# A change to a kernel

A Trainium2 kernel in raw Bass. Each change is traced through the code before it is run; then its result is given, and at the end why.

## The inputs

The reference program's inputs, by name, type and shape:

~~~text
L0_attn_x: float32 [2, 2048, 256]
L0_attn_Wq: float32 [256, 256]
L0_attn_bq: float32 [256]
L0_attn_Wk: float32 [256, 256]
L0_attn_bk: float32 [256]
L0_attn_Wv: float32 [256, 256]
L0_attn_bv: float32 [256]
L0_attn_Wo: float32 [256, 256]
L0_attn_bo: float32 [256]
L0_ffn_w1: float32 [8, 256, 128]
L0_ffn_b1: float32 [8, 128]
L0_ffn_w2: float32 [8, 128, 256]
L0_ffn_b2: float32 [8, 256]
L0_ffn_centroids: float32 [8, 256]
L0_ffn_w_route: float32 [8, 256]
L0_c: float32 [2, 256]
L0_wmod: float32 [256, 1536]
~~~

## The kernel

This version passes the check below. Parts that the changes do not touch are left out, as marked.

~~~python
import math
import concourse.bass as bass
from concourse import mybir
from contextlib import ExitStack
F32 = mybir.dt.float32
F32R = mybir.dt.float32r
ALU = mybir.AluOpType
ACT = mybir.ActivationFunctionType
AXX = mybir.AxisListType.X
P = 128
LN_EPS = 1e-5
DEN_EPS = 1e-6
NORM_EPS2 = 1e-24
GATE_MIN = 0.25
class Unit:
    def __init__(self, it, h, n_units, per_batch):
        self.it, self.h, self.n_units, self.per_batch = it, h, n_units, per_batch
    def plus(self, d):
        k = self.h + d
        return Unit(self.it + k // 2 if k // 2 else self.it, k % 2, self.n_units, self.per_batch)
    def __bool__(self):
        return not isinstance(self.it, int) or 0 <= 2 * self.it + self.h < self.n_units
    def nth(self, i):
        return isinstance(self.it, int) and 2 * self.it + self.h == i
    def count(self, n=1, c=0):
        return self.it * (2 * n) + (self.h * n + c)
    def tile(self, t):
        return self.it * 4 + (2 * self.h + t)
    def batch(self):
        return self.it // (self.per_batch // 2)
def wait(eng, sem, value):
    if isinstance(value, int) and value <= 0:
# ... lines 33 to 39 stand in the diff
    NE, _, HID = w1.shape
    NC = E // P
    NT = S // P
    NU = NT // 2
    UPB = NU // B
    D = 16
    NH = E // D
    assert NC == 2 and HID == P and NE == 8 and B == 2 and UPB % 2 == 0 and NU >= 8
    NP = NE // 2
    ctx = ExitStack()
    with ctx:
        def sb(name, shape, dt=F32):
            return ctx.enter_context(nc.sbuf_tensor(name, shape, dt))
        def sem(name):
            return ctx.enter_context(nc.semaphore(name))
        def unit(u):
            return Unit(u // 2, u % 2, NU, UPB)
        def pipeline(eng, step, start, loop_from, loop_to, stop=NU):
            for u in range(start, loop_from):
                step(unit(u))
            with eng.Fori(loop_from // 2, loop_to // 2) as it:
                for h in range(2):
                    step(Unit(it, h, NU, UPB))
            for u in range(loop_to, stop):
                step(unit(u))
        x_sb = sb("x_sb", [P, NT, E])
        q_sb = sb("q_sb", [P, NT, E])
        ident = sb("ident", [P, P])
        ones_r = sb("ones_r", [P, P], F32R)
        ones_f = ones_r[:, :].bitcast(F32)
# ... lines 70 to 75 left out
        c_den = sb("c_den", [P, NC, B])
        c_rec = sb("c_rec", [P, NC, B])
        c_silu = sb("c_silu", [P, NC, B])
# ... lines 79 to 82 left out
        mod_col = sb("mod_col", [P, 4, B])
        mod_row = sb("mod_row", [P, B, 4, E])
# ... lines 85 to 87 left out
        wqkv_raw = q_sb[:, 0:NC * 3, :].rearrange("p (c k) e -> p c (k e)", c=NC)
        m_hi = sb("m_hi", [P, B, NC, E], F32R)
        m_lo = sb("m_lo", [P, B, NC, E], F32R)
        qz_hi = sb("qz_hi", [P, NC, E], F32R)
        qz_lo = sb("qz_lo", [P, NC, E], F32R)
        hid = sb("hid", [P, 2, 2, 2 * P])
        hid_g = sb("hid_g", [P, 2, 2, 2 * P])
# ... lines 95 to 114 stand in the diff
        w_hi = sb("w_hi", [P, 2 * NE, E], F32R)
# ... lines 116 to 125 stand in the diff
        stats = sb("stats", [P, 2, 2, 6])
        mv = sb("mv", [P, 2, 2, 2])
# ... lines 128 to 133 left out
        tr_hi = sb("tr_hi", [P, 2, NC, 2 * P], F32R)
        tr_lo = sb("tr_lo", [P, 2, NC, 2 * P], F32R)
        e_sb = sb("e_sb", [P, 2, 2 * E])
        sel_f = e_sb[:, :, :].rearrange("p t (e q) -> p (t e) q", q=P)
        k_sb = sb("k_sb", [P, 2, 2, E])
# ... lines 139 to 145 stand in the diff
        den = sb("den", [P, 2, NH])
        den_e = sb("den_e", [P, 2, NH])
# ... lines 148 to 156 left out
        g_exp = sb("g_exp", [P, 2, NE])
        g_sel = sb("g_sel", [P, 2, NE])
# ... lines 159 to 165 stand in the diff
        d_c = sem("d_c"); d_wmod = [sem(f"d_wmod{k}") for k in range(3)]; d_qkv = sem("d_qkv"); d_wo = sem("d_wo")
        d_w = sem("d_w"); d_small = sem("d_small")
        x_in = [sem(f"x_in{h}") for h in range(2)]
        y_out = [sem(f"y_out{h}") for h in range(2)]
        const_step = sem("const_step"); const_ready = sem("const_ready")
        c_exp_ready = sem("c_exp_ready"); silu_step = sem("silu_step"); c_rep_ready = sem("c_rep_ready")
# ... lines 172 to 181 stand in the diff
        a_qk = sem("a_qk"); a_v = sem("a_v"); a_exp = sem("a_exp"); a_vs = sem("a_vs"); a_neg = sem("a_neg")
        a_fm = sem("a_fm"); a_ks = sem("a_ks"); a_kst = sem("a_kst"); a_kv = sem("a_kv"); a_acc = sem("a_acc")
        acc_zero = sem("acc_zero")
        f_ksum = sem("f_ksum"); f_ksrow = sem("f_ksrow"); f_step = sem("f_step"); f_kvm = sem("f_kvm")
        f_m = sem("f_m"); f_m_read = sem("f_m_read"); f_ready = sem("f_ready")
        o_prod = sem("o_prod"); o_den = sem("o_den"); o_z = sem("o_z"); o_qz = sem("o_qz"); o_tp = sem("o_tp")
        o_hi = sem("o_hi"); o_lo = sem("o_lo"); o_y = sem("o_y"); o_x1 = sem("o_x1")
        e_st = sem("e_st"); e_stats = sem("e_stats"); e_rstd = sem("e_rstd"); e_xc = sem("e_xc")
        e_h = sem("e_h"); e_sq = sem("e_sq"); e_n2 = sem("e_n2"); e_rn = sem("e_rn")
        e_tp = sem("e_tp"); e_hi = sem("e_hi"); e_lo = sem("e_lo")
        e_route = sem("e_route"); e_lgs = sem("e_lgs"); e_lgT = sem("e_lgT"); e_gstep = sem("e_gstep")
        e_shift = sem("e_shift"); e_gexp = sem("e_gexp"); e_gnat = sem("e_gnat"); e_gTp = sem("e_gTp")
        e_gT = sem("e_gT")
        e_f1 = sem("e_f1"); e_gb = sem("e_gb"); e_gelu = sem("e_gelu"); e_mul = sem("e_mul")
        e_hhi = sem("e_hhi"); e_hlo = sem("e_hlo"); e_f2 = sem("e_f2"); e_yg = sem("e_yg"); e_y = sem("e_y")
        met_v = sem("met_v"); met_g = sem("met_g"); met_t = sem("met_t")
        def wait_alone(eng, met, on, value):
            wait(eng, on, value)
            if not isinstance(value, int):
                eng.sem_inc(met, 1)
        block = ctx.enter_context(nc.Block())
        @block.sync
        def _(sp):
            def load_x(it, h):
                t = it * 4 + 2 * h
                wait(sp, x_in[h], it * 16)
                sp.dma_start(x_sb[:, bass.ds(t, 2), :], x_tiles[:, bass.ds(t, 2), :]).then_inc(x_in[h], 16)
# ... lines 209 to 215 stand in the diff
            for to, of in small:
                sp.dma_start(to, of).then_inc(d_small, 16)
# ... lines 218 to 227 left out
            def store(u):
                wait(sp, e_y, u.count(1, 1))
                sp.dma_start(out_tiles[:, bass.ds(u.tile(0), 2), :],
                             x_sb[:, bass.ds(u.tile(0), 2), :]).then_inc(y_out[u.h], 16)
            pipeline(sp, store, 0, 2, NU - 2)
# ... lines 233 to 235 left out
        def _(pool):
            gp = nc.gpsimd
            gp.memset(ident[:, :], 0.0).then_inc(const_step, 1)
            gp.memset(sel_f[:, :, :], 0.0).then_inc(const_step, 1)
            gp.memset(head_mask[:, :], 1.0).then_inc(const_step, 1)
# ... lines 241 to 253 left out
            gp.affine_select(out=heads, in_=heads, compare_op=ALU.is_ge, fill=0.0,
                             base=D - 1, pattern=[[D, P // D], [0, D]], channel_multiplier=-1)\
              .then_inc(const_ready, 1)
            gp.memset(k_sum[:, :, :], 0.0).then_inc(a_kst, 1)
            def rstd_a(u):
                h = u.h
                wait(pool, a_stats, u.count(1, 1))
                wait(pool, a_xn, u.count(1, -1))
                gp.tensor_tensor(rstd[:, h, :], var_eps[:, h, :], minus_half[:, 0:2], ALU.pow).then_inc(a_pow, 1)
                wait(pool, a_pow, u.count(1, 1))
                gp.tensor_tensor(neg_mr[:, h, :], neg_mean[:, h, :], rstd[:, h, :], ALU.mult).then_inc(a_rstd, 1)
            def split_lo(u):
# ... lines 266 to 268 left out
                gp.tensor_tensor(tr_lo[:, h, :, :], tr_f[:, h, :, :], tr_hi[:, h, :, :].bitcast(F32), ALU.subtract)\
                  .then_inc(a_lo, 1)
            def add_ksum(u):
                b = u.batch()
                for t in range(2):
                    wait(pool, a_fm, u.count(2, t + 1))
# ... lines 275 to 280 stand in the diff
                if u.plus(1):
# ... lines 282 to 287 stand in the diff
            split_lo(u0)
            def make_prod(u):
                if u.nth(0):
                    pool.wait_ge(f_ksrow, 1)
                if u.nth(5):
                    pool.wait_ge(f_ksrow, B)
                wait_alone(pool, met_g, o_z, u.count(1, 0))
                gp.tensor_tensor(prod[:, :, :], q_sb[:, bass.ds(u.tile(0), 2), :],
                                 ksum_row[:, bass.ds(u.batch(), 1), :].to_broadcast([P, 2, E]),
                                 ALU.mult).then_inc(o_prod, 1)
            def make_qz(u):
                wait(pool, o_z, u.count(1, 1))
                wait_alone(pool, met_g, o_tp, u.count(1, 0))
                q4 = q_sb[:, bass.ds(u.tile(0), 2), :].rearrange("p t (h d) -> p (t h) d", d=D)
                n4 = qz[:, :, :].rearrange("p t (h d) -> p (t h) d", d=D)
                z4 = z[:, :, :].rearrange("p t (h o) -> p (t h) o", o=1).to_broadcast([P, 2 * NH, D])
                gp.tensor_tensor(n4, q4, z4, ALU.mult).then_inc(o_qz, 1)
            def rstd_e(u):
                wait(pool, e_stats, u.count(1, 1))
                wait(pool, e_h, u.count(1, -1))
                if u.nth(0):
                    pool.wait_ge(a_xn, NU)
                gp.tensor_tensor(rstd[:, u.h, :], var_eps[:, u.h, :], minus_half[:, 0:2], ALU.pow)\
                  .then_inc(e_rstd, 1)
            def norm_e(u):
                wait(pool, e_n2, u.count(1, 1))
                wait(pool, e_gnat, u.count(1, -1))
                gp.tensor_tensor(h_rn[:, u.h, :], h_n2c[:, u.h, :], minus_half[:, 0:2], ALU.pow)\
                  .then_inc(e_rn, 1)
            def lo_e(u, p):
                s = p % 2
                wait(pool, e_hhi, u.count(NP, p + 1))
                wait(pool, e_f2, u.count(NP, p - 1))
                gp.tensor_tensor(hid_lo[:, s, :, :], hid_g[:, s, :, :], hid_hi[:, s, :, :].bitcast(F32),
                                 ALU.subtract).then_inc(e_hlo, 1)
            def exp_gates(u):
                wait_alone(pool, met_g, e_shift, u.count(1, 1))
                gp.tensor_tensor(g_exp[:, :, :].rearrange("p t e -> p (t e)"), euler[:, :],
                                 shifted[:, :, :].rearrange("p t e -> p (t e)"), ALU.pow).then_inc(e_gexp, 1)
            def add_experts(u):
                wait_alone(pool, met_g, e_yg, u.count(1, 1))
                xt = x_sb[:, bass.ds(u.tile(0), 2), :]
                gp.tensor_tensor(xt, xt, y_g[:, :, :], ALU.add).then_inc(e_y, 1)
            def step_e(u):
                if u.plus(4):
                    make_prod(u.plus(4))
                if u.plus(1):
                    norm_e(u.plus(1))
                if u:
                    lo_e(u, 0)
                if u.plus(-1):
                    add_experts(u.plus(-1))
                if u:
# ... lines 341 to 350 stand in the diff
                    rstd_e(u.plus(3))
            pipeline(gp, step_a, 0, 2, NU - 4, NU - 2)
            make_prod(u0)
            step_a(unit(NU - 2))
            make_qz(u0)
            make_prod(unit(1))
            make_qz(unit(1))
            step_a(unit(NU - 1))
            add_ksum(unit(NU - 1))
            rstd_e(u0)
# ... lines 361 to 367 stand in the diff
            ac = nc.scalar
            wmod_chunks = wmod.rearrange("(c p) n -> p c n", p=P)
# ... lines 370 to 374 left out
            ac.activation(c_exp[:, :, :], c_sb[:, :, :], ACT.Exp, scale=-1.0).then_inc(c_exp_ready, 1)
            def normalise(u):
                wait(act, a_rstd, u.count(1, 1))
                wait(act, a_tp, u.count(1, -1))
                for t in range(2):
                    last = ac.activation(nat[:, u.h, t, :], x_sb[:, u.tile(t), :], ACT.Identity,
                                         bias=neg_mr[:, u.h, t:t + 1], scale=rstd[:, u.h, t:t + 1])
                last.then_inc(a_xn, 1)
# ... lines 383 to 391 left out
            def negative_part(u, t):
                wait(act, a_qk, u.count(2, t + 1))
                if u.nth(0):
                    act.wait_ge(sel_ready, 1)
                ac.activation(e_sb[:, t, :], bank[2 + t][:, :], ACT.Relu, scale=-1.0).then_inc(a_neg, 1)
            def exp_qk(u, t):
                wait(act, a_neg, u.count(2, t + 1))
                ac.activation(e_sb[:, t, :], e_sb[:, t, :], ACT.Exp, scale=-1.0).then_inc(a_exp, 1)
# ... lines 400 to 419 left out
            def hi_o(u):
                wait(act, o_tp, u.count(1, 1))
                wait(act, o_y, u.count(2, 0))
                ac.activation(qz_hi[:, :, :].rearrange("p c n -> p (c n)"), bank[0][:, :], ACT.Copy).then_inc(o_hi, 1)
            def square(u):
                wait(act, e_h, u.count(1, 1))
                wait(act, e_n2, u.count(1, -1))
                for t in range(2):
                    wait(act, e_sq, u.count(2, t))
                    ac.activation(sq[:, :], nat[:, u.h, t, :], ACT.Square,
                                  accum_out=h_n2[:, u.h, t:t + 1]).then_inc(e_sq, 1)
            def hi_e(u):
                wait(act, e_tp, u.count(1, 1))
                wait(act, e_f1, u.count(NP, -NP))
                ac.activation(tr_hi[:, u.h, :, :].rearrange("p c n -> p (c n)"), bank[0][:, :], ACT.Copy)\
# ... lines 435 to 445 stand in the diff
                wait(act, e_mul, u.count(NP, p - 1))
                for j in range(2):
                    e = 2 * p + j
                    last = ac.activation(hid[:, s, j, :], bank[2 + s][:, 2 * P * j:2 * P * (j + 1)], ACT.Gelu,
                                         bias=b1_sb[:, e:e + 1])
                last.then_inc(e_gelu, 1)
            def hi_hid(u, p):
# ... lines 453 to 455 left out
                ac.activation(hid_hi[:, s, :, :].rearrange("p j n -> p (j n)"),
                              hid_g[:, s, :, :].rearrange("p j n -> p (j n)"), ACT.Copy).then_inc(e_hhi, 1)
            def step_e(u):
                n = u.plus(1)
                if u:
                    gelu(u, 0)
                if u.plus(3):
                    hi_o(u.plus(3))
                if u:
                    hi_hid(u, 0)
                if n:
                    keep_logits(n)
                if u:
                    gelu(u, 1)
                    hi_hid(u, 1)
                    gelu(u, 2)
                    hi_hid(u, 2)
                if u.plus(2):
                    square(u.plus(2))
                if u:
                    gelu(u, 3)
                if u.plus(2):
                    hi_e(u.plus(2))
                if u:
                    hi_hid(u, 3)
                if n:
                    keep_gates(n)
# ... lines 483 to 487 left out
        def _(pe):
            te = nc.tensor
            def mm3(out_ap, l_hi, l_lo, r_hi, r_lo, start, stop):
                te.matmul(out_ap, l_hi, r_hi, start=start, stop=False)
                te.matmul(out_ap, l_hi, r_lo, start=False, stop=False)
                return te.matmul(out_ap, l_lo, r_hi, start=False, stop=stop)
# ... lines 494 to 500 left out
            def tp_a(u):
                wait(pe, a_xn, u.count(1, 1))
                wait(pe, a_hf, u.count(1, -1))
                transposes(nat[:, u.h, :, :], bank[u.h]).then_inc(a_tp, 1)
            def qk(u, t):
# ... lines 506 to 508 left out
                tok = slice(t * P, (t + 1) * P)
# ... lines 510 to 515 left out
            def v(u):
                h = u.h
                wait(pe, a_vs, u.count(1, -1))
                for t in range(2):
                    tok = slice(t * P, (t + 1) * P)
# ... lines 521 to 524 left out
            def kv(u):
# ... lines 526 to 529 left out
                if u.nth(0):
                    pe.wait_ge(modrow_step, MODROW_STEPS * B)
                for c in range(NC):
                    f = slice(c * P, (c + 1) * P)
                    for t in range(2):
                        last = te.matmul(bank[6 + h][:, f], v_sb[:, h, t, f], k_sb[:, h, t, f],
# ... lines 536 to 545 left out
            u0 = unit(0)
            pe.wait_ge(const_ready, 1)
            tp_a(u0)
            pe.wait_ge(d_wmod[0], 16)
            pe.wait_ge(c_rep_ready, 1)
            for k in range(4):
# ... lines 552 to 558 stand in the diff
                    pe.wait_ge(d_wmod[1 + k], 16)
                    for c in range(NC):
                        last = te.matmul(bank[6 + k][:, :], c_rep[:, c, b, :],
# ... lines 562 to 569 left out
            pipeline(te, step_a, 1, 2, NU - 4, NU - 3)
            def sum_k(b, to):
                pe.wait_ge(a_kst, 2 * UPB * (b + 1) + 1)
                te.matmul(to, ones_f, k_sum[:, b, :], start=True, stop=True).then_inc(f_ksum, 1)
            def make_m(b, to):
                pe.wait_ge(f_kvm, b + 1)
# ... lines 576 to 584 stand in the diff
            make_m(0, bank[1])
            def tp_o(u):
# ... lines 587 to 590 left out
            def attend(u, t):
                b = u.batch()
# ... lines 593 to 602 stand in the diff
                if u.plus(1):
                    wait(pe, o_x1, u.count(1, 2))
                transposes(nat[:, u.h, :, :], bank[0]).then_inc(e_tp, 1)
            def route(u):
                h = u.h
# ... lines 608 to 626 stand in the diff
                wait(pe, e_gelu, u.count(NP, p - 1))
                for j in range(2):
                    e = 2 * p + j
                    to = bank[2 + s][:, 2 * P * j:2 * P * (j + 1)]
                    for c in range(NC):
                        last = mm3(to, w1_hi[:, c, e, :], w1_lo[:, c, e, :], tr_hi[:, h, c, :], tr_lo[:, h, c, :],
                                   c == 0, c == NC - 1)
                last.then_inc(e_f1, 1)
            def spread_gates(u, p):
                s = p % 2
                if p == 0:
                    wait(pe, e_gT, u.count(1, 1))
                wait(pe, e_mul, u.count(NP, p - 1))
                for j in range(2):
                    last = te.matmul(bank[4 + s][:, 2 * P * j:2 * P * (j + 1)], sel[:, 2 * p + j, :], gT[:, u.h, :],
                                     start=True, stop=True)
                last.then_inc(e_gb, 1)
# ... lines 644 to 657 stand in the diff
                                   w2_lo[:, e, :], False, p == NP - 1 and j == 1)
                last.then_inc(e_f2, 1)
            def step_e(u):
                n = u.plus(1)
                if u:
                    first(u, 0)
                    spread_gates(u, 0)
                if u.plus(3):
                    tp_o(u.plus(3))
                if n:
                    route(n)
                if u.plus(-1):
                    second(u.plus(-1), 3)
                if u:
                    first(u, 1)
                    spread_gates(u, 1)
                if n:
                    tp_logits(n)
                if u:
                    second(u, 0)
                if u.plus(3):
                    attend(u.plus(3), 0)
                if u:
                    first(u, 2)
                    spread_gates(u, 2)
                    second(u, 1)
                if u.plus(3):
                    attend(u.plus(3), 1)
                if u:
                    first(u, 3)
                    spread_gates(u, 3)
                if u.plus(2):
                    tp_e(u.plus(2))
                if u:
                    second(u, 2)
                if n:
                    tp_gates(n)
            pe.wait_ge(f_m_read, 1)
            step_a(unit(NU - 2))
            tp_o(u0)
            step_a(unit(NU - 1))
            pe.wait_ge(f_ready, 1)
# ... lines 700 to 726 stand in the diff
                x_ready()
                for t in range(2):
                    last = ve.bn_stats(stats[:, h, t, :], x_sb[:, u.tile(t), :])
# ... lines 730 to 736 left out
                ve.tensor_scalar(neg_mean[:, h, :], mv[:, h, :, 0], -1.0, None, ALU.mult)
                ve.tensor_scalar(var_eps[:, h, :], mv[:, h, :, 1], LN_EPS, None, ALU.add).then_inc(done, 1)
            def stats_a(u):
                stats_of(u, lambda: dve.wait_ge(x_in[u.h], (u.it + 1) * 16), a_st, a_stats, a_rstd)
            u0 = unit(0)
            stats_a(u0)
            dve.wait_ge(c_exp_ready, 1)
            ve.tensor_scalar(c_den[:, :, :], c_exp[:, :, :], 1.0, None, ALU.add).then_inc(silu_step, 1)
# ... lines 745 to 747 left out
            TT(c_silu[:, :, :], c_sb[:, :, :], c_rec[:, :, :], ALU.mult).then_inc(silu_step, 1)
            dve.wait_ge(silu_step, 3)
            for c in range(NC):
                last = ve.tensor_copy(c_rep[:, c, :, :],
                                      c_silu[:, c, :].rearrange("p (b o) -> p b o", o=1).to_broadcast([P, B, P]))
# ... lines 753 to 756 left out
            for c in range(NC):
                dve.wait_ge(qkv_step, c + 1)
                last = TT(wqkv_lo[:, c, :], wqkv_raw[:, c, :], wqkv_hi[:, c, :].bitcast(F32), ALU.subtract)
            last.then_inc(qkv_ready, 1)
            dve.wait_ge(d_small, 16 * N_SMALL)
            dve.wait_ge(zero_rows, 1)
            ve.tensor_copy(bqk_t[32:33, :], bqk_raw[32:33, :]).then_inc(bqk_step, 1)
# ... lines 764 to 773 stand in the diff
                ga, sb_ = (bank[6][:, k * E:(k + 1) * E] for k in range(2))
                cb, gb = (bank[7][:, k * E:(k + 1) * E] for k in range(2))
                ve.tensor_copy(mod_row[:, b, 1, :], sb_)
                ve.tensor_scalar(mod_row[:, b, 2, :], cb, 1.0, None, ALU.add)
                for i, (k, src) in enumerate(((0, ga), (3, gb))):
                    n = MODROW_STEPS * b + 4 * i
                    wait(dve, modrow_step, n)
                    ve.tensor_scalar(gate_sign[:, :], src, 0.0, 2.0, ALU.is_ge, ALU.mult).then_inc(modrow_step, 1)
                    wait(dve, modrow_step, n + 1)
                    ve.scalar_tensor_tensor(gate_abs[:, :], gate_sign[:, :], -1.0, src, ALU.add, ALU.mult)\
                        .then_inc(modrow_step, 1)
                    wait(dve, modrow_step, n + 2)
                    ve.tensor_scalar(gate_size[:, :], gate_abs[:, :], GATE_MIN, None, ALU.max)\
                        .then_inc(modrow_step, 1)
# ... lines 788 to 811 stand in the diff
                wait(dve, a_v, u.count(1, -1))
                ve.tensor_copy(tr_hi[:, h, :, :], tr_f[:, h, :, :]).then_inc(a_hi, 1)
            def feature_map(u, t):
# ... lines 815 to 819 left out
                ve.scalar_tensor_tensor(q_sb[:, u.tile(t), :], bank[2 + t][:, 0:E], 1.0, e_sb[:, t, 0:E],
                                        ALU.add, ALU.max)
                ve.scalar_tensor_tensor(k_sb[:, h, t, :], bank[2 + t][:, E:2 * E], 1.0, e_sb[:, t, E:2 * E],
                                        ALU.add, ALU.max).then_inc(a_fm, 1)
            def add_kv(u):
                b = u.batch()
# ... lines 826 to 828 left out
                TT(acc, acc, bank[6 + u.h][:, 0:E], ALU.add).then_inc(a_acc, 1)
            def split_weights(u):
# ... lines 831 to 833 left out
                src = w_raw[:, bass.ds(i, 1), :]
                hi = w_hi[:, bass.ds(i, 1), :]
                ve.tensor_copy(hi, src).then_inc(w_hi_done, 1)
                wait(dve, w_hi_done, u.count(1, 1))
                TT(w_lo[:, bass.ds(i, 1), :], src, hi.bitcast(F32), ALU.subtract).then_inc(w_ready, 1)
            def step_a(u):
                if u.plus(-2):
                    add_kv(u.plus(-2))
# ... lines 842 to 851 stand in the diff
                feature_map(u, 1)
                if u.plus(3):
                    stats_a(u.plus(3))
            dve.wait_ge(const_ready, 1)
            ve.tensor_copy(sel[:, :, :], sel_f[:, :, :]).then_inc(sel_ready, 1)
            split_a(u0)
            stats_a(unit(2))
# ... lines 859 to 862 left out
            pipeline(ve, step_a, 1, 2, NU - 4, NU - 3)
            def mask_kv(b, sums):
                dve.wait_ge(f_ksum, b + 1)
                ve.tensor_copy(ksum_row[:, b, :], sums).then_inc(f_ksrow, 1)
                dve.wait_ge(f_ksrow, b + 1)
                dve.wait_ge(a_acc, UPB * (b + 1))
                wait(dve, f_m, b)
                for c in range(NC):
                    last = ve.scalar_tensor_tensor(kv_b[:, c, :], ksum_row[:, b, c * P:(c + 1) * P],
                                                   bv_sb[:, c:c + 1], kv_acc[:, b, c, :], ALU.mult, ALU.add)
                last.then_inc(f_step, 1)
                dve.wait_ge(f_step, 2 * b + 1)
                for c in range(NC):
                    last = TT(kv_m[:, c, :], kv_b[:, c, :], head_mask[:, :], ALU.mult)
                last.then_inc(f_kvm, 1)
            def split_m(b, product):
                dve.wait_ge(f_m, b + 1)
                for c in range(NC):
                    last = TT(m_f[:, c, :], product[:, c * E:(c + 1) * E], mod_row[:, b, 0, :], ALU.mult)
                last.then_inc(f_m_read, 1)
                dve.wait_ge(f_m_read, b + 1)
                ve.tensor_copy(m_hi[:, b, :, :], m_f[:, :, :]).then_inc(f_step, 1)
                dve.wait_ge(f_step, 2 * b + 2)
                TT(m_lo[:, b, :, :], m_f[:, :, :], m_hi[:, b, :, :].bitcast(F32), ALU.subtract)\
                    .then_inc(f_ready, 1)
            def denominators(u):
                wait(dve, o_prod, u.count(1, 1))
                wait(dve, o_qz, u.count(1, 0))
                ve.tensor_reduce(den[:, :, :].rearrange("p t h -> p (t h)"),
                                 prod[:, :, :].rearrange("p t (h d) -> p (t h) d", d=D),
                                 axis=AXX, op=ALU.add).then_inc(o_den, 1)
                wait(dve, o_den, u.count(2, 1))
                ve.tensor_scalar(den_e[:, :, :], den[:, :, :], DEN_EPS, None, ALU.add).then_inc(o_den, 1)
                wait(dve, o_den, u.count(2, 2))
                ve.reciprocal(z[:, :, :], den_e[:, :, :]).then_inc(o_z, 1)
            def lo_o(u):
                wait(dve, o_hi, u.count(1, 1))
                TT(qz_lo[:, :, :].rearrange("p c n -> p (c n)"), bank[0][:, :],
# ... lines 901 to 906 stand in the diff
                def x_ready():
                    if u.nth(0):
# ... lines 909 to 911 left out
            def modulate_e(u):
                h, b = u.h, u.batch()
                if u.nth(0):
# ... lines 915 to 919 left out
                for t in range(2):
                    ve.scalar_tensor_tensor(xc[:, t, :], x_sb[:, u.tile(t), :], mv[:, h, t, 0:1],
                                            mod_row[:, b, 2, :], ALU.subtract, ALU.mult).then_inc(e_xc, 1)
# ... lines 923 to 927 left out
            def clip_norm(u):
                wait(dve, e_sq, u.count(2, 2))
                wait(dve, e_rn, u.count(1, -1))
                ve.tensor_scalar(h_n2c[:, u.h, :], h_n2[:, u.h, :], NORM_EPS2, None, ALU.max).then_inc(e_n2, 1)
            def lo_e(u):
                h = u.h
                wait(dve, e_hi, u.count(1, 1))
                TT(tr_lo[:, h, :, :].rearrange("p c n -> p (c n)"), bank[0][:, :],
                   tr_hi[:, h, :, :].rearrange("p c n -> p (c n)").bitcast(F32), ALU.subtract).then_inc(e_lo, 1)
            def gate(u, p):
# ... lines 938 to 941 left out
                TT(hid_g[:, s, :, :].rearrange("p j n -> p (j n)"), hid[:, s, :, :].rearrange("p j n -> p (j n)"),
                   bank[4 + s][:, :], ALU.mult).then_inc(e_mul, 1)
            G = 8
            def gates_a(u):
# ... lines 946 to 948 left out
                TT(cosw[:, :, :], lg[:, :, 0:NE],
                   cent_rn[:, :].rearrange("p (o e) -> p o e", o=1).to_broadcast([P, 2, NE]), ALU.mult)\
                    .then_inc(e_gstep, 1)
                wait(dve, e_gstep, u.count(G, 1))
                for t in range(2):
                    last = ve.scalar_tensor_tensor(logit[:, t, :], cosw[:, t, :], h_rn[:, u.h, t:t + 1],
                                                   lg[:, t, NE:2 * NE], ALU.mult, ALU.add)
                last.then_inc(e_gstep, 1)
                wait_alone(dve, met_v, e_gstep, u.count(G, 2))
                for t in range(2):
                    last = ve.max(top[:, t, :], logit[:, t, :])
                last.then_inc(e_gstep, 1)
                wait(dve, e_gstep, u.count(G, 3))
                TT(shifted[:, :, :], logit[:, :, :], top[:, :, 0:1].to_broadcast([P, 2, NE]), ALU.subtract)\
                    .then_inc(e_shift, 1)
                TT(chosen[:, :, :], logit[:, :, :], top[:, :, 1:2].to_broadcast([P, 2, NE]), ALU.is_ge)\
                    .then_inc(e_gstep, 1)
            def gates_b(u):
                wait(dve, e_gstep, u.count(G, 4))
                wait(dve, e_gexp, u.count(1, 1))
                TT(g_sel[:, :, :], g_exp[:, :, :], chosen[:, :, :], ALU.mult).then_inc(e_gstep, 1)
                wait(dve, e_gstep, u.count(G, 5))
                ve.tensor_reduce(g_sum[:, :], g_sel[:, :, :], axis=AXX, op=ALU.add).then_inc(e_gstep, 1)
                wait(dve, e_gstep, u.count(G, 6))
                ve.reciprocal(g_rec[:, :], g_sum[:, :]).then_inc(e_gstep, 1)
# ... lines 974 to 983 stand in the diff
                wait(dve, e_f2, u.count(NP, NP))
                wait(dve, e_y, u.count(1, 0))
                for t in range(2):
                    last = TT(y_g[:, t, :], bank[6 + t][:, 0:E], mod_row[:, b, 3, :], ALU.mult)
                last.then_inc(e_yg, 1)
            def step_e(u):
                n = u.plus(1)
                if n:
                    clip_norm(n)
                if u:
                    gate(u, 0)
                if u.plus(3):
                    lo_o(u.plus(3))
                if u.plus(-1):
                    scale_experts(u.plus(-1))
                if u.plus(4):
                    denominators(u.plus(4))
                if u:
                    gate(u, 1)
                if n:
                    gates_a(n)
                if u.plus(2):
                    modulate_e(u.plus(2))
                if u:
                    gate(u, 2)
                if u.plus(3):
                    add_attention(u.plus(3))
                if n:
                    gates_b(n)
                if u:
                    gate(u, 3)
                if u.plus(2):
                    lo_e(u.plus(2))
# ... lines 1017 to 1022 stand in the diff
            step_a(unit(NU - 2))
            lo_o(u0)
            denominators(unit(1))
            step_a(unit(NU - 1))
            add_attention(u0)
# ... lines 1028 to 1040 stand in the diff
    import concourse.bacc as bacc
    from concourse.bass_utils import run_bass_kernel_spmd
    a = {k.replace("L0_", ""): np.asarray(v) for k, v in inputs.items()}
    B, S, E = a["attn_x"].shape
    route = np.concatenate([a["ffn_centroids"].T, a["ffn_w_route"].T], axis=1)
    given = {
        "x": a["attn_x"].reshape(B * S, E),
        "wqkvT": np.concatenate([a["attn_Wq"].T, a["attn_Wk"].T, a["attn_Wv"].T], axis=1),
        "rows": np.concatenate([a["attn_bq"], a["attn_bk"], a["attn_bo"]]).reshape(1, 3 * E),
# ... lines 1050 to 1053 left out
        "b2": np.concatenate([a["ffn_b2"], a["ffn_b2"]]),
# ... lines 1055 to 1067 left out
~~~

## The check

Each version is built for the chip and then run in the instruction-level simulator with its race detector on. The run must end, and the outputs must be finite and agree with the reference within bounds. A version can fail by a data race, a semaphore race, a deadlock, NaN or inf, wrong values, a read of memory that it has not written, or a refusal by the build. The simulator fills memory that was never written with NaN and refuses most reads of bytes that still belong to an earlier tile.

## Change 1, to the kernel above

~~~diff
--- before.py
+++ after.py
@@ -33,7 +33,7 @@
         return
     eng.wait_ge(sem, value)
 MODROW_STEPS = 8
-N_SMALL = 4
+N_SMALL = 5
 def adaln_block(nc, x, wqkvT, rows, cols, woT, w1, w2, b2, cT, wmod, out):
     S, E = x.shape
     B = cT.shape[1]
@@ -95,20 +95,19 @@
         hid_hi = sb("hid_hi", [P, 2, 2, 2 * P], F32R)
         hid_lo = sb("hid_lo", [P, 2, 2, 2 * P], F32R)
         before = [m[:, :, :, :].rearrange("p s j n -> p (s j n)") for m in (hid, hid_g, hid_hi)]
-        rows_raw, b2_raw = before[0][0:33, 0:3 * E], before[0][0:2 * NE, 3 * E:4 * E]
+        rows_raw, b2_raw = before[0][0:33, 0:3 * E], before[0][0:48, 3 * E:4 * E]
         bqk_raw, bo_raw = rows_raw[:, 0:2 * E], rows_raw[:, 2 * E:3 * E]
-        bo_g = before[1][0:33, 0:2 * E].rearrange("p (b e) -> p b e", b=B)
         c_rep = before[1][:, 2 * E:4 * E].rearrange("p (c b n) -> p c b n", c=NC, b=B)
         bqk_t = before[2][0:33, 0:2 * E]
-        bo_t = before[2][0:33, 2 * E:4 * E].rearrange("p (b e) -> p b e", b=B)
-        gate_sign, gate_abs, gate_size = (q_sb[:, 10 + i, :] for i in range(3))
+        b2_t = before[2][0:48, 2 * E:3 * E]
+        gate_sign, gate_abs, gate_size, bo_sb = (q_sb[:, 10 + i, :] for i in range(4))
         bqk_r = sb("bqk_r", [P, 2 * E], F32R)
         cols_sb = sb("cols_sb", [P, NC * 2 * NE + NC + NE])
         route_raw = cols_sb[:, 0:NC * 2 * NE].rearrange("p (c n) -> p c n", c=NC)
         bv_sb = cols_sb[:, NC * 2 * NE:NC * 2 * NE + NC]
         b1_sb = cols_sb[:, NC * 2 * NE + NC:]
         wo_sb = sb("wo_sb", [P, NC, E])
-        bo_r = sb("bo_r", [P, B, E], F32R)
+        ga_bo = sb("ga_bo", [P, B, E])
         w_raw = q_sb[:, NT - 2 * NE:NT, :]
         w1_raw = w_raw[:, 0:NE, :].rearrange("p (c g) (k j) -> p c (g k) j", c=NC, k=E // HID)
         w2_raw = w_raw[:, NE:2 * NE, :]
@@ -116,10 +115,9 @@
         w_lo = sb("w_lo", [P, 2 * NE, E], F32R)
         w1_hi, w1_lo = (m[:, 0:NE, :].rearrange("p (c g) (k j) -> p c (g k) j", c=NC, k=E // HID) for m in (w_hi, w_lo))
         w2_hi, w2_lo = (m[:, NE:2 * NE, :] for m in (w_hi, w_lo))
-        b2_hi = sb("b2_hi", [P, E], F32R)
-        b2_lo = sb("b2_lo", [P, E], F32R)
-        route_hi = sb("route_hi", [P, NC, 2 * NE], F32R)
-        route_lo = sb("route_lo", [P, NC, 2 * NE], F32R)
+        b2_r = sb("b2_r", [P, E], F32R)
+        route_r = sb("route_r", [P, NC, 4 * NE], F32R)
+        fold = sb("fold", [4 * NE, 2 * NE])
         cent_sq = sb("cent_sq", [P, NC, NE])
         cent_n2 = sb("cent_n2", [P, NE])
         cent_rn = sb("cent_rn", [P, NE])
@@ -139,7 +137,7 @@
         xc, y_g = k_sb[:, 0, :, :], k_sb[:, 1, :, :]
         v_sb = sb("v_sb", [P, 2, 2, E])
         sq = v_sb[:, 0, 0, :]
-        lg_t = v_sb[0:2 * NE, 1, 0, :]
+        lg_t = v_sb[0:4 * NE, 1, 0, :]
         k_sum = sb("k_sum", [P, B, E])
         kv_acc = sb("kv_acc", [P, B, NC, P])
         ksum_row = sb("ksum_row", [P, B, E])
@@ -159,7 +157,7 @@
         g_sum = sb("g_sum", [P, 2])
         g_rec = sb("g_rec", [P, 2])
         g_f = sb("g_f", [P, 2, NE])
-        g_hilo = sb("g_hilo", [P, 2, 2 * NE], F32R)
+        g_hilo = sb("g_hilo", [P, 2, 2, 4 * NE], F32R)
         gT = sb("gT", [P, 2, 2 * P], F32R)
         bank = [ctx.enter_context(nc.psum_tensor(f"bank{i}", [P, 512], F32)) for i in range(8)]
         chunks = "p (c n) -> p c n"
@@ -172,10 +170,11 @@
         modcol_done = sem("modcol_done"); modcol_ready = sem("modcol_ready")
         modrow_done = sem("modrow_done"); modrow_step = sem("modrow_step")
         qkv_step = sem("qkv_step"); qkv_ready = sem("qkv_ready")
-        zero_rows = sem("zero_rows"); sel_ready = sem("sel_ready"); cent_done = sem("cent_done"); cent_n2_ready = sem("cent_n2_ready")
+        zero_rows = sem("zero_rows"); sel_ready = sem("sel_ready"); ones_ready = sem("ones_ready"); cent_done = sem("cent_done"); cent_n2_ready = sem("cent_n2_ready")
         cent_ready = sem("cent_ready")
         w_hi_done = sem("w_hi_done"); w_ready = sem("w_ready")
         small_step = sem("small_step")
+        bo_ready = sem("bo_ready"); ga_bo_ready = sem("ga_bo_ready"); a_bo = sem("a_bo")
         small_ready = sem("small_ready"); bqk_step = sem("bqk_step"); bqk_ready = sem("bqk_ready")
         a_st = sem("a_st"); a_stats = sem("a_stats"); a_pow = sem("a_pow"); a_rstd = sem("a_rstd")
         a_xn = sem("a_xn"); a_tp = sem("a_tp"); a_hf = sem("a_hf"); a_hi = sem("a_hi"); a_lo = sem("a_lo")
@@ -209,7 +208,7 @@
             x_tiles = x.rearrange("(t p) e -> p t e", p=P)
             out_tiles = out.rearrange("(t p) e -> p t e", p=P)
             small = [(rows_raw[0:1, :], rows), (rows_raw[32:33, :], rows), (cols_sb[:, :], cols),
-                     (b2_raw, b2)]
+                     (b2_raw[0:2 * NE, :], b2), (b2_raw[32:32 + 2 * NE, :], b2)]
             assert len(small) == N_SMALL
             load_x(0, 0)
             sp.dma_start(wqkv_raw[:, :, :], wqkvT.rearrange("(c p) n -> p c n", p=P)).then_inc(d_qkv, 16)
@@ -275,6 +274,11 @@
                     wait_alone(pool, met_g, a_kst, u.count(2, t + 1))
                     add = gp.tensor_tensor(k_sum[:, b, :], k_sum[:, b, :], k_sb[:, u.h, t, :], ALU.add)
                     add.then_inc(a_kst, 1)
+            def add_bo(u):
+                wait_alone(pool, met_g, a_xn, u.count(1, 1))
+                xt = x_sb[:, bass.ds(u.tile(0), 2), :]
+                gp.tensor_tensor(xt, xt, ga_bo[:, bass.ds(u.batch(), 1), :].to_broadcast([P, 2, E]), ALU.add)\
+                  .then_inc(a_bo, 1)
             def step_a(u):
                 if u.plus(2):
                     rstd_a(u.plus(2))
@@ -282,6 +286,10 @@
                     split_lo(u.plus(1))
                 if u.plus(-1):
                     add_ksum(u.plus(-1))
+                if u.nth(2):
+                    pool.wait_ge(ga_bo_ready, B)
+                if u.plus(-2):
+                    add_bo(u.plus(-2))
             u0 = unit(0)
             rstd_a(u0)
             rstd_a(u0.plus(1))
@@ -341,10 +349,10 @@
                     lo_e(u, 1)
                 if u.plus(1):
                     exp_gates(u.plus(1))
+                if u:
+                    lo_e(u, 2)
                 if u.plus(4):
                     make_qz(u.plus(4))
-                if u:
-                    lo_e(u, 2)
                 if u:
                     lo_e(u, 3)
                 if u.plus(3):
@@ -361,7 +369,10 @@
             step_e(unit(-2))
             pool.wait_ge(cent_n2_ready, 1)
             gp.tensor_tensor(cent_rn[:, :], cent_n2[:, :], minus_half[:, :], ALU.pow).then_inc(cent_ready, 1)
-            pipeline(gp, step_e, -1, 2, NU - 4)
+            step_e(unit(-1))
+            add_bo(unit(NU - 2))
+            add_bo(unit(NU - 1))
+            pipeline(gp, step_e, 0, 2, NU - 4)
             add_experts(unit(NU - 1))
         @block.scalar
         def _(act):
@@ -435,11 +446,11 @@
                   .then_inc(e_hi, 1)
             def keep_logits(u):
                 wait(act, e_route, u.count(1, 1))
-                ac.activation(lg_t[:, :], bank[1][0:2 * NE, 0:2 * P], ACT.Copy).then_inc(e_lgs, 1)
+                ac.activation(lg_t[:, :], bank[1][0:4 * NE, 0:2 * P], ACT.Copy).then_inc(e_lgs, 1)
             def keep_gates(u):
                 wait(act, e_gTp, u.count(1, 1))
                 wait(act, e_gb, u.count(NP, -NP))
-                ac.activation(gT[0:2 * NE, u.h, :], bank[1][0:2 * NE, 0:2 * P], ACT.Copy).then_inc(e_gT, 1)
+                ac.activation(gT[0:8 * NE, u.h, :], bank[1][0:8 * NE, 0:2 * P], ACT.Copy).then_inc(e_gT, 1)
             def gelu(u, p):
                 s = p % 2
                 wait(act, e_f1, u.count(NP, p + 1))
@@ -552,7 +563,9 @@
                 for c in range(NC):
                     last = te.matmul(bank[5][:, k * B:(k + 1) * B], wmod_sb[:, c, k * P:(k + 1) * P],
                                      c_silu[:, c, :], start=(c == 0), stop=(c == NC - 1))
-            last.then_inc(modcol_done, 1)
+            pe.wait_ge(d_small, 16 * N_SMALL)
+            pe.wait_ge(ones_ready, 1)
+            te.matmul(bank[5][:, E:2 * E], ones_f[0:1, :], bo_raw[0:1, :], start=True, stop=True).then_inc(modcol_done, 1)
             def mod_rows(b):
                 wait(pe, modrow_step, MODROW_STEPS * b)
                 for k in range(2):
@@ -576,9 +589,14 @@
                 for c in range(NC):
                     last = te.matmul(to[:, c * E:(c + 1) * E], kv_m[:, c, :], wo_sb[:, c, :], start=True, stop=True)
                 last.then_inc(f_m, 1)
+            pe.wait_ge(small_ready, 1)
             pe.wait_ge(a_hf, NU - 3)
             sum_k(0, bank[0][:, 0:E])
+            for c in range(NC):
+                last = te.matmul(bank[0][:, E:E + NE], ones_f, cent_sq[:, c, :], start=(c == 0), stop=(c == NC - 1))
+            last.then_inc(cent_done, 1)
             pe.wait_ge(f_ksrow, 1)
+            pe.wait_ge(cent_n2_ready, 1)
             step_a(unit(NU - 3))
             pe.wait_ge(d_wo, 16)
             pe.wait_ge(a_hf, NU - 2)
@@ -593,10 +611,9 @@
                 wait(pe, o_lo, u.count(1, 1))
                 tok = slice(t * P, (t + 1) * P)
                 to = bank[0][:, t * E:(t + 1) * E]
-                te.matmul(to, ones_r[:, :], bo_r[:, b, :], start=True, stop=False)
                 for c in range(NC):
                     last = mm3(to, qz_hi[:, c, tok], qz_lo[:, c, tok], m_hi[:, b, c, :], m_lo[:, b, c, :],
-                               False, c == NC - 1)
+                               c == 0, c == NC - 1)
                 last.then_inc(o_y, 1)
             def tp_e(u):
                 wait(pe, e_h, u.count(1, 1))
@@ -608,19 +625,20 @@
                 wait(pe, e_lo, u.count(1, 1))
                 wait(pe, e_gT, u.count(1, 0))
                 for c in range(NC):
-                    last = mm3(bank[1][0:2 * NE, 0:2 * P], route_hi[:, c, :], route_lo[:, c, :],
-                               tr_hi[:, h, c, :], tr_lo[:, h, c, :], c == 0, c == NC - 1)
+                    for k, part in enumerate((tr_hi, tr_lo)):
+                        last = te.matmul(bank[1][0:4 * NE, 0:2 * P], route_r[:, c, :], part[:, h, c, :],
+                                         start=(c == 0 and k == 0), stop=(c == NC - 1 and k == 1))
                 last.then_inc(e_route, 1)
             def tp_logits(u):
                 wait_alone(pe, met_t, e_lgs, u.count(1, 1))
                 for t in range(2):
-                    last = te.transpose(bank[1][:, t * 2 * NE:(t + 1) * 2 * NE], lg_t[:, t * P:(t + 1) * P],
-                                        ident[0:2 * NE, 0:2 * NE])
+                    last = te.matmul(bank[1][:, t * 2 * NE:(t + 1) * 2 * NE], lg_t[:, t * P:(t + 1) * P],
+                                     fold[:, :], start=True, stop=True)
                 last.then_inc(e_lgT, 1)
             def tp_gates(u):
-                wait(pe, e_gnat, u.count(1, 1))
-                for t in range(2):
-                    last = te.transpose(bank[1][0:2 * NE, t * P:(t + 1) * P], g_hilo[:, t, :].bitcast(F32), ident[:, :])
+                wait_alone(pe, met_t, e_gnat, u.count(1, 1))
+                for t in range(2):
+                    last = te.transpose(bank[1][0:8 * NE, t * P:(t + 1) * P], g_hilo[:, t, :, :].rearrange("p d k -> p (d k)").bitcast(F32), ident[:, :])
                 last.then_inc(e_gTp, 1)
             def first(u, p):
                 h, s = u.h, p % 2
@@ -644,14 +662,15 @@
             def second(u, p):
                 s = p % 2
                 wait(pe, e_hlo, u.count(NP, p + 1))
+                if u.nth(0) and p == 0:
+                    pe.wait_ge(f_ready, B)
                 if p == 0:
                     wait(pe, e_yg, u.count(1, 0))
                 for t in range(2):
                     tok = slice(t * P, (t + 1) * P)
                     to = bank[6 + t][:, 0:E]
                     if p == 0:
-                        te.matmul(to, gT[:, u.h, tok], b2_hi[:, :], start=True, stop=False)
-                        te.matmul(to, gT[:, u.h, tok], b2_lo[:, :], start=False, stop=False)
+                        te.matmul(to, gT[:, u.h, tok], b2_r[:, :], start=True, stop=False)
                     for j in range(2):
                         e = 2 * p + j
                         last = mm3(to, hid_hi[:, s, j, tok], hid_lo[:, s, j, tok], w2_hi[:, e, :],
@@ -700,27 +719,21 @@
             attend(u0, 0)
             attend(u0, 1)
             kv(unit(NU - 1))
-            sum_k(1, bank[2][:, 0:E])
-            pe.wait_ge(small_ready, 1)
-            for c in range(NC):
-                last = te.matmul(bank[3][:, 0:NE], ones_f, cent_sq[:, c, :], start=(c == 0), stop=(c == NC - 1))
-            last.then_inc(cent_done, 1)
+            sum_k(1, bank[5][:, 0:E])
             step_e(unit(-2))
-            make_m(1, bank[4])
+            step_e(unit(-1))
+            make_m(1, bank[7])
             pe.wait_ge(w_ready, NU)
-            step_e(unit(-1))
-            pe.wait_ge(f_ready, B)
-            pe.wait_ge(cent_n2_ready, 1)
             pipeline(te, step_e, 0, 2, NU - 4)
             second(unit(NU - 1), 3)
         @block.vector
         def _(dve):
             ve = nc.vector
             TT = ve.tensor_tensor
-            for rows in (bqk_r[:, :], bo_r[:, :, :], b2_hi[:, :], b2_lo[:, :], gT[:, :, :]):
+            for rows in (bqk_r[:, :], b2_r[:, :], gT[:, :, :], g_hilo[:, :, :, :]):
                 last = ve.memset(rows.bitcast(F32), 0.0)
             last.then_inc(zero_rows, 1)
-            ve.memset(ones_r[:, :].bitcast(F32), 1.0)
+            ve.memset(ones_r[:, :].bitcast(F32), 1.0).then_inc(ones_ready, 1)
             ve.memset(kv_acc[:, :, :, :], 0.0).then_inc(acc_zero, 1)
             def stats_of(u, x_ready, st, done, pooled):
                 h = u.h
@@ -764,10 +777,21 @@
             ve.tensor_copy(bqk_r[0:1, :], bqk_raw[0:1, :])
             dve.wait_ge(bqk_step, 1)
             TT(bqk_r[32:33, :], bqk_raw[32:33, :], bqk_t[32:33, :].bitcast(F32), ALU.subtract).then_inc(bqk_ready, 1)
+            n = 2 * NE
+            ve.tensor_copy(route_r[:, :, 0:n], route_raw)
+            ve.tensor_copy(b2_r[0:n, :], b2_raw[0:n, :])
+            ve.tensor_copy(b2_t[32:32 + n, :], b2_raw[32:32 + n, :]).then_inc(small_step, 1)
+            dve.wait_ge(small_step, 1)
+            TT(route_r[:, :, n:2 * n], route_raw, route_r[:, :, 0:n].bitcast(F32), ALU.subtract)
+            TT(b2_r[32:32 + n, :], b2_raw[32:32 + n, :], b2_t[32:32 + n, :].bitcast(F32), ALU.subtract)
+            TT(cent_sq[:, :, :], route_raw[:, :, 0:NE], route_raw[:, :, 0:NE], ALU.mult)
+            dve.wait_ge(const_ready, 1)
+            TT(fold[:, :], ident[0:2 * n, 0:n], ident[0:2 * n, n:2 * n], ALU.add).then_inc(small_ready, 1)
             dve.wait_ge(modcol_done, 1)
             mc = bank[5][:, 0:4 * B].rearrange("p (k b) -> p k b", b=B)
             ve.tensor_copy(mod_col[:, 0:2, :], mc[:, 0:2, :])
             ve.tensor_scalar(mod_col[:, 2:4, :], mc[:, 2:4, :], 1.0, None, ALU.add).then_inc(modcol_ready, 1)
+            ve.tensor_copy(bo_sb, bank[5][:, E:2 * E]).then_inc(bo_ready, 1)
             stats_a(u0.plus(1))
             def mod_rows(b):
                 dve.wait_ge(modrow_done, b + 1)
@@ -788,24 +812,9 @@
                     wait(dve, modrow_step, n + 3)
                     ve.scalar_tensor_tensor(mod_row[:, b, k, :], gate_sign[:, :], -1.0, gate_size[:, :],
                                             ALU.add, ALU.mult).then_inc(modrow_step, 1)
-            def split_bo():
-                dve.wait_ge(modrow_step, MODROW_STEPS * B)
-                for row in (0, 32):
-                    for b in range(B):
-                        last = TT(bo_g[row:row + 1, b, :], bo_raw[row:row + 1, :], mod_row[row:row + 1, b, 0, :],
-                                  ALU.mult)
-                last.then_inc(small_step, 1)
-                ve.tensor_copy(b2_hi[0:2 * NE, :], b2_raw)
-                ve.tensor_copy(route_hi[:, :, :], route_raw).then_inc(small_step, 1)
-            def split_small():
-                dve.wait_ge(small_step, 2)
-                ve.tensor_copy(bo_t[32:33, :, :], bo_g[32:33, :, :]).then_inc(small_step, 1)
-                ve.tensor_copy(bo_r[0:1, :, :], bo_g[0:1, :, :])
-                TT(b2_lo[0:2 * NE, :], b2_raw, b2_hi[0:2 * NE, :].bitcast(F32), ALU.subtract)
-                TT(route_lo[:, :, :], route_raw, route_hi[:, :, :].bitcast(F32), ALU.subtract)
-                dve.wait_ge(small_step, 3)
-                TT(bo_r[32:33, :, :], bo_g[32:33, :, :], bo_t[32:33, :, :].bitcast(F32), ALU.subtract)
-                TT(cent_sq[:, :, :], route_raw[:, :, 0:NE], route_raw[:, :, 0:NE], ALU.mult).then_inc(small_ready, 1)
+                dve.wait_ge(bo_ready, 1)
+                dve.wait_ge(modrow_step, MODROW_STEPS * (b + 1))
+                TT(ga_bo[:, b, :], bo_sb, mod_row[:, b, 0, :], ALU.mult).then_inc(ga_bo_ready, 1)
             def split_a(u):
                 h = u.h
                 wait(dve, a_hf, u.count(1, 1))
@@ -842,10 +851,6 @@
                 split_weights(u)
                 if u.plus(1):
                     split_a(u.plus(1))
-                if u.nth(NU - 4):
-                    split_bo()
-                if u.nth(NU - 3):
-                    split_small()
                 if u.nth(NU - 1):
                     dve.wait_ge(w_ready, NU)
                 feature_map(u, 0)
@@ -901,6 +906,10 @@
                    qz_hi[:, :, :].rearrange("p c n -> p (c n)").bitcast(F32), ALU.subtract).then_inc(o_lo, 1)
             def add_attention(u):
                 wait(dve, o_y, u.count(2, 2))
+                if u.nth(0):
+                    dve.wait_ge(a_bo, NU - 2)
+                if u.nth(NU - 2):
+                    dve.wait_ge(a_bo, NU)
                 xt = x_sb[:, bass.ds(u.tile(0), 2), :]
                 TT(xt, xt, bank[0][:, :].rearrange("p (t e) -> p t e", t=2), ALU.add).then_inc(o_x1, 1)
             def stats_e(u):
@@ -974,10 +983,12 @@
                 wait(dve, e_gstep, u.count(G, 7))
                 wait(dve, e_gTp, u.count(1, 0))
                 rec = g_rec[:, :].rearrange("p (t o) -> p t o", o=1).to_broadcast([P, 2, NE])
+                rec2 = g_rec[:, :].rearrange("p (t d o) -> p t d o", d=1, o=1).to_broadcast([P, 2, 2, NE])
+                two = [m[:, :, :].rearrange("p t (d e) -> p t d e", d=1).to_broadcast([P, 2, 2, NE]) for m in (g_sel, g_f)]
                 TT(g_f[:, :, :], g_sel[:, :, :], rec, ALU.mult)
-                TT(g_hilo[:, :, 0:NE], g_sel[:, :, :], rec, ALU.mult).then_inc(e_gstep, 1)
+                TT(g_hilo[:, :, :, 0:NE], two[0], rec2, ALU.mult).then_inc(e_gstep, 1)
                 wait(dve, e_gstep, u.count(G, 8))
-                TT(g_hilo[:, :, NE:2 * NE].bitcast(F32), g_f[:, :, :], g_hilo[:, :, 0:NE].bitcast(F32), ALU.subtract)\
+                TT(g_hilo[:, :, :, NE:2 * NE].bitcast(F32), two[1], g_hilo[:, :, :, 0:NE].bitcast(F32), ALU.subtract)\
                     .then_inc(e_gnat, 1)
             def scale_experts(u):
                 b = u.batch()
@@ -1017,6 +1028,8 @@
                 if u.plus(3):
                     stats_e(u.plus(3))
             mask_kv(0, bank[0][:, 0:E])
+            dve.wait_ge(cent_done, 1)
+            ve.tensor_scalar(cent_n2[:, :], bank[0][:, E:E + NE], NORM_EPS2, None, ALU.max).then_inc(cent_n2_ready, 1)
             step_a(unit(NU - 3))
             split_m(0, bank[1])
             denominators(u0)
@@ -1028,13 +1041,12 @@
             add_kv(unit(NU - 2))
             add_kv(unit(NU - 1))
             stats_e(u0)
-            mask_kv(1, bank[2][:, 0:E])
-            dve.wait_ge(cent_done, 1)
-            ve.tensor_scalar(cent_n2[:, :], bank[3][:, 0:NE], NORM_EPS2, None, ALU.max).then_inc(cent_n2_ready, 1)
             step_e(unit(-2))
-            split_m(1, bank[4])
+            mask_kv(1, bank[5][:, 0:E])
             dve.wait_ge(cent_ready, 1)
-            pipeline(ve, step_e, -1, 2, NU - 4)
+            step_e(unit(-1))
+            split_m(1, bank[7])
+            pipeline(ve, step_e, 0, 2, NU - 4)
             scale_experts(unit(NU - 1))
 def kernel(**inputs):
     import numpy as np
~~~

### Trace

1. Hunks in order.
- N_SMALL goes 4 to 5.
- Staging: `b2_raw` and `b2_t` are 48 rows, `bo_sb` is q_sb tile 13, `ga_bo` replaces `bo_r`.
- Weights: `b2_r`, `route_r` and `fold` replace hi/lo pairs. `lg_t` gets 32 rows, `g_hilo` is [P,2,2,32].
- New semaphores: ones_ready, bo_ready, ga_bo_ready, a_bo.
- SP: a fifth small DMA.
- Pool: `add_bo`, its calls, and `lo_e(u, 2)` before `make_qz`.
- ACT: copies of 32 and 64 rows.
- PE: a bias matmul in bank 5, centroid sums moved to bank 0 after `sum_k(0)`, `attend` without bias rows, new route, fold and gate transposes, one b2 matmul. `sum_k(1)` goes to bank 5 and `make_m(1)` to bank 7.
- DVE: early small splits, `ga_bo`, an a_bo wait, wider `g_hilo`, `cent_n2` after `mask_kv(0)`, and `mask_kv(1)`/`split_m(1)` moved.

2. Small loads. The list has two rows, cols and two b2 entries: 5, so the assert holds. `d_small` reaches 80 and both DVE and PE wait for 80, the full count. b2 supplies 16 rows for partitions 0:16 and 32:48 of `b2_raw`, columns 768:1024 of the 1024-wide hid.

3. Small splits. `route_r[:, :, 0:n]` has no increment of its own. The increment on the later `b2_t` copy covers it, because the VectorE queue is strict FIFO, and `dve.wait_ge(small_step, 1)` precedes both subtractions. At rows 32:48 both inputs start at partition 32, one quadrant. `fold` reads ident after const_ready: 32 by 16, two stacked identities.

4. Bank 5 bias. The K=1 fp32 matmul writes columns 256:512 with `start=True`. The Trainium skill's PSUM page says that start clears bits over the bank, not data; the modulation sums in columns 0:8 are already complete. ones_ready and d_small cover its operands, and modcol_done now sits on this last matmul. Could bank 5 be rewritten before the `bo_sb` copy, which follows modcol_ready? The writers in `v` are left out, but any needs `split_a`, later on DVE.

5. Logits and gates. Route rows 0:16 are hi times (tr_hi + tr_lo), rows 16:32 lo times the same, and `fold` adds them to [128,16]. `g_hilo` columns 16:32 and 48:64 stay zero from the memset, so gT rows 0:16 meet b2 hi and rows 32:48 meet b2 lo. `sel` must be zero at rows 32:48. Its memset is printed, its fills are left out. The four-dimensional TT operands have three free dimensions: 2, 2, 8. e_gstep still reaches 8 per unit. Bank 1 stays serial through e_lgs, e_gnat and e_gT.

6. `if u.nth(2): pool.wait_ge(ga_bo_ready, B)`. The pipeline runs units 0 and 1 statically, and unit 2 inside Fori, where `nth` is False as `it` is not an int. This wait is never emitted. Does anything else order ga_bo before `add_bo(0)`? At unit 2, `rstd_a(4)` waits a_stats >= 5, and `stats_a(4)` is in DVE `step_a(1)`. The calls of `mod_rows` are left out, but step_a and the printed sequence after the pipeline contain none, so they precede `step_a(1)`. FIFO completion then carries both ga_bo writes. The dead wait is covered.

7. `add_bo` against normalise: it waits a_xn >= u+1, so ACT has finished reading that x, and DVE statistics lie behind a_rstd. Units 0..NU-3 are done by Pool `step_a(NU-1)`, so a_bo = NU-2 and `add_attention(u0)` proceeds. Pool reaches that point using denominators(1) and tp_o(u0), both issued before DVE's wait.

8. `if u.nth(NU - 2): dve.wait_ge(a_bo, NU)`. Unit NU-2 is `u.plus(3)` of NU-5, the last trip in the loop, so this is also dead. Cover: DVE `denominators(4)` in step_e(0) waits o_prod from `make_prod(4)`, which Pool runs after `add_bo(NU-1)`. Each Q7 core finishes its share in order, and completion needs all cores, so the earlier adds are done by then. The last two adds are ordered as well.

9. Pool swap. `lo_e(u, 2)` needs second(u,0) and hi_hid(u,2). Those need first(u,2) after attend(u+3,0), whose qz was made one step earlier. `make_qz(u+4)` feeds only later steps, and `exp_gates` still comes first. No cycle.

10. Moved finals. PE: sum_k(1) bank 5, step_e(-2), step_e(-1), make_m(1) bank 7. DVE: step_e(-2), mask_kv(1), cent_ready, step_e(-1), split_m(1). make_m waits f_kvm >= 2, after both add_kv and the bank 5 read. spread_gates later writes bank 5 behind that. second(0,0) is static, so its f_ready >= 2 wait exists and protects bank 7. Any aliases of kv_b, kv_m and m_f are in omitted lines.

11. Bank 0 centroid sums. PE issues, without a wait between:
`sum_k(0, bank[0][:, 0:E])`, incrementing f_ksum, then
`te.matmul(bank[0][:, E:E + NE], ones_f, cent_sq[:, c, :], ...)` twice, incrementing cent_done.
Only then comes `pe.wait_ge(f_ksrow, 1)`.
DVE `mask_kv(0)` does `dve.wait_ge(f_ksum, 1)` and `ve.tensor_copy(ksum_row[:, b, :], sums)` from bank 0, columns 0:256, all partitions. It waits cent_done only afterwards.
So is the DVE read ordered against the two writes to columns 256:264? f_ksum rises when the sum matmul completes, and both sides go on from there. f_ksrow orders only PE work after the centroid matmuls, and cent_done only the second DVE read. Nothing orders the pair.

12. Does disjointness of columns save it? The PSUM page says a TensorE write and a VectorE read in one bank and quadrant collide even at disjoint columns, with wrong read data, and that guarding must be by bank. Both accesses cover all four quadrants of bank 0. In the removed code the sums were in banks 2 and 3, so this overlap is new. The centroid matmuls are short and could finish before the DVE copy starts, but that is timing, not an order.

13. Weighing. Arithmetic, counts and deadlock order close, and the two dead waits are covered transitively. The first fault expected is the unordered PE write and DVE read of bank 0 around `mask_kv(0)`. If only bytes were compared it would go unnoticed. The forecast is a PSUM bank conflict reported as a race, with moderate confidence.

Verdict before the run: it fails with a data race (chance of passing: 42 in 100).

### Result

The version failed with a data race.

~~~text
PsumBankConflict: PSUM bank conflict (core 0): DVE READ(bank0) and the earlier PE WRITE(bank0) both use PSUM bank 0, partitions 0-31, and nothing orders them: the earlier instruction is PE instruction #462 and engine DVE is only synchronized with PE instructions through #460.
Prior Instruction I-1668 :  PE Matmult out=[dt.float32@bank0_set+256:[[512, 128], [1, 8]]] in=[dt.float32@cent_sq_set+8:[[16, 128], [1, 8]], dt.float32@ones_r_set:[[128, 128], [1, 128]]] start_tensor_calc=False stop_tensor_calc=True tile_size=(128, 128) tile_position=(0, 0)  update:S[cent_done]++1
Current Instruction I-3575 : DVE TensorCopy wait:S[f_ksum]>=1 out=[dt.float32@ksum_row_set:[[512, 128], [1, 256]]] in=[dt.float32@bank0_set:[[512, 128], [1, 256]]]  update:S[f_ksrow]++1
~~~

## Trying a fix

Step 11 found this fault: PE #462, I-1668, is the last centroid matmul into bank 0, while the `f_ksum` wait of I-3575 synchronizes DVE only through #460, the `sum_k(0)` matmul. The existing wait on `cent_done` has to precede `mask_kv(0, ...)`, whose copy is the first bank 0 read.

~~~diff
--- before.py
+++ after.py
@@ -1028,6 +1028,6 @@
                 if u.plus(3):
                     stats_e(u.plus(3))
+            dve.wait_ge(cent_done, 1)
             mask_kv(0, bank[0][:, 0:E])
-            dve.wait_ge(cent_done, 1)
             ve.tensor_scalar(cent_n2[:, :], bank[0][:, E:E + NE], NORM_EPS2, None, ALU.max).then_inc(cent_n2_ready, 1)
             step_a(unit(NU - 3))
~~~

`cent_done` rises with the second centroid matmul, so both DVE reads of bank 0 follow all three PE writes. PE needs neither `f_ksrow` nor `cent_n2_ready` before that increment, so the earlier wait closes no cycle, and no count changes. Later PE writes remain behind `cent_n2_ready`. The remaining risk is a second fault hidden until now, in the moved finals, the dead waits around `add_bo` or left-out lines. Chance of passing: 78 in 100.

The patched version passed the check.

The pass confirms that waiting on `cent_done` before `mask_kv(0, ...)` orders both DVE reads of bank 0; no fault hidden behind the first showed, and the patched version was not run on a chip. The patch cures the fault. It gives up only the unsafe overlap of the `ksum_row` copy with the centroid matmuls. Moving `pe.wait_ge(f_ksrow, 1)` ahead of those matmuls is another place, untested.

## Why change 1 failed

The deciding rule is on the Trainium skill's PSUM page: PSUM is guarded by bank and 32-partition quadrant, not by address, so disjoint columns do not help. Before the change the centroid sums went to bank 3 and their neighbour `sum_k(1)` to bank 2, while `sum_k(0)` had bank 0 to itself until its reader had raised f_ksrow.

A chip is exposed too: an overlap raises `PSUM_COLLISION`, and a colliding reader mostly gets wrong data. Whether the two accesses overlap there was not run.

The trace in hindsight. Steps 11 and 12 decided it: step 11 found the write that f_ksum does not cover, and step 12 closed the disjoint-column excuse with the bank rule.

Steps 4, 6 and 10 lean on left-out lines: the writers in `v`, the calls of `mod_rows`, and aliases of kv_b. Step 5 leaves the fills of `sel` unseen. The patched version keeps the two dead waits, and its pass supports the orders given in steps 6 and 8 in the simulator.

To carry over. When a matmul group is moved into a PSUM bank that another group shares, check each read of that bank by another engine against each matmul that writes the same 32-partition quadrants, whatever columns they use. Either the read waits for a semaphore that is raised only once that matmul has completed (an increment on a trailing nop does not show that), or the matmul waits until the read is done.
